# A change to a kernel

A Trainium2 kernel in raw Bass. Each change is traced through the code before it is run; then its result is given, and at the end why.

## The inputs

From the reference program:

~~~python
kernel_name = 'mk_adaln_ffn_d1_seqx_r4_c4f3bc'
~~~

The reference program's inputs, by name, type and shape:

~~~text
x: float32 [8, 256, 512]
cond_2048: float32 [8, 512]
L0_cond_W_ih: float32 [512, 1536]
L0_cond_W_hh: float32 [512, 1536]
L0_cond_b_ih: float32 [1536]
L0_cond_b_hh: float32 [1536]
L0_ffn_w_gate: float32 [512, 8]
L0_ffn_w_gate_up: float32 [8, 512, 512]
L0_ffn_w_down: float32 [8, 256, 512]
L0_ffn_w_sh_gate_up: float32 [512, 2048]
L0_ffn_w_sh_down: float32 [1024, 512]
~~~

## The kernel

This version passes the check below. Parts that the changes do not touch are left out, as marked.

~~~python
from contextlib import ExitStack
import numpy as np
import concourse.bass as bass
from concourse import mybir
ALU = mybir.AluOpType
ACT = mybir.ActivationFunctionType
AX = mybir.AxisListType
F32 = mybir.dt.float32
F16 = mybir.dt.float16
U32 = mybir.dt.uint32
U8 = mybir.dt.uint8
P = 128
B, T, D = 8, 256, 512
KC = 4
E = 8
TB = 32
NBLK = T // TB
N = TB * B
SUB = 16
CH = 2048
NCHUNK = 24
A_SH = 2.0 ** -64
A_RT = 2.0 ** -74
CB = 1024.0
QUOTA = 4300.0
QUOTA_F = 3150.0
CATCH_UP = 3600.0
WINDOW_0 = 2300.0
WINDOW = 2000.0
WINDOW_A = 2600.0
EARLY = 9
GU_MAX = (0, 2, 4, 6, 8, 10, 12)
NEV = 4
BLOCKS = [(32 * k, 32) for k in range(7)] + [(224, 16), (240, 16)]
class Flow:
    def __init__(self, nc, ctx):
        self.nc, self.ctx = nc, ctx
        self.q = {k: [] for k in ("pe", "dve", "act", "sp")}
        self.count = {}
        self.sems = {}
    def sem(self, name):
        self.sems[name] = self.ctx.enter_context(self.nc.semaphore(name))
        self.count[name] = 0
        return name
    def op(self, eng, fn, waits=(), post=None, by=1):
        if post is not None:
            self.count[post] += by
        self.q[eng].append((tuple(w for w in waits if w is not None), fn, post, by))
        return (post, self.count[post]) if post is not None else None
    def play(self, eng, e):
        met = {}
        for waits, fn, post, by in self.q[eng]:
            need = {}
            for s, v in waits:
                need[s] = max(need.get(s, 0), v)
            for s, v in need.items():
# ... lines 57 to 62 left out
def adaln_ffn(nc, x, h0, wih, whh, bih, bhh, wr, wgu, wd, ident, iota, y):
    with ExitStack() as ctx:
        f = Flow(nc, ctx)
        def psum(name):
            return ctx.enter_context(nc.psum_tensor(name, [P, 512], F32))
        arena = ctx.enter_context(nc.sbuf_tensor("arena", [P, 212800], U8))
        gi_d = nc.dram_tensor("gi_scratch", [NBLK, P, 12, N], F32)
        def view(off, n, dt):
            size = 2 if dt == F16 else 4
            return arena[:, off:off + n * size].bitcast(dt)
# ... lines 73 to 76 left out
        SHIFT = 2
        W_HH, W_GU, W_D = 0, 12, 60
        W_IH = 72
        X_MAX = W_GU + SHIFT + 16
        D_MAX = W_GU + SHIFT + 32
        U0 = 87 * CH
        def raw(slot, n):
            return view(slot * CH, n * 512, F32)
        def half(slot, part):
            return view(slot * CH + part * 1024, 512, F16)
# ... lines 87 to 90 left out
        xp_raw = U0 + 20480
        XS = [U0 + 4096, U0 + 24576]
        ev = [view(o, 256, F32) for o in (71 * CH, 71 * CH + 1024, 86 * CH, 86 * CH + 1024)]
        X = [view(o, 256, F32) for o in (U0 + 24576, U0 + 25600, 86 * CH)]
        AH = [view(o, 512, F16).rearrange("p (s n) -> p s n", s=2) for o in (U0 + 26624, U0 + 27648, 86 * CH + 1024)]
        g0 = U0 + 28672
        Tt = view(g0, 576, F32).rearrange("p (f m) -> p f m", f=12)
        g0 += 2304
        Hs, zh, qq, zc, nc1 = [view(g0 + 128 * k, 32, F32) for k in range(5)]
        h0f = qq
# ... lines 101 to 104 left out
        idf = view(c0, 128, F32)
        idh = view(c0 + 512, 128, F16)
        sc = view(c0 + 768, 32, F32)
        iot = view(c0 + 896, 8, F32)
        bi = view(c0 + 928, 12, F32)
        bh = view(c0 + 976, 12, F32)
        bs = view(c0 + 1024, 12, F32)
        wr_h = view(c0 + 1072, 64, F16).rearrange("p (s n) -> p s n", s=2)
        hst = [view(c0 + 1200 + 256 * k, 128, F16).rearrange("p (c q n) -> p c q n", q=4, c=KC) for k in range(2)]
        mx = view(c0 + 1712, 48, F32)
        gcol = view(c0 + 1904, 16, F32)
        rt = view(c0 + 1968, 128, F32)
        wr_raw = rt[:, 0:32]
        cmb = view(c0 + 2480, 32, F16).rearrange("p (t s e) -> p t s e", t=2, s=2)
        idx = view(c0 + 2544, 16, U32)
        assert c0 + 2608 <= 212800
        for n_ in ("ld_a", "ld_x0", "ld_x1", "ld_ih0", "ld_ih1", "ld_hh0", "ld_hh1", "ld_e0", "ld_e1", "ld_l0", "ld_l1",
                   *(f"ld_gu{q}" for q in range(6)), *(f"ld_d{q}" for q in range(3)), "ld_gi0",
                   "ld_gi1", "ld_xy", "ld_xp", "st_y", "prep_v", "prep_a", "prep_p", "gi_p", "gi_a",
                   "gru_p", "gru_v", "gru_a", "ffn_p", "ffn_v", "ffn_a"):
            f.sem(n_)
        for k in range(NEV):
            f.sem(f"st_gi{k}")
        def ld(out, in_, post, *waits):
            return f.op("sp", lambda e: e.dma_start(out, in_), waits, post, 16)
        def pv(fn, *waits):
            return f.op("dve", fn, waits, "prep_v")
        def pa(fn, *waits):
            return f.op("act", fn, waits, "prep_a")
        def col(k):
            return sc[:, k:k + 1]
        (PX0, PIH, PHH, PR, PH, PX, PGU, PD) = range(8)
        SX0, SIH, SHH, SR, SH_, SX, SGU, SD = range(8, 16)
        (C_SH, C_TR, C_TN, C_GI, C_GI0, C_IR, C_MIR, C_TG, C_OUT, C_T0, C_T1) = range(16, 27)
        def piece(w, dst, first, n, sem, *waits):
            return ld(raw(dst, n), w[:, 512 * first:512 * (first + n)], sem, *waits)
        v_xp, v_xs, v_gi_piece, v_st = {}, {}, {}, {}
        def load_xp(p):
            v_xp[p] = ld(view(xp_raw, 1024, F32), x[:, 1024 * p:1024 * (p + 1)], "ld_xp", v_xs.get(p - 1))
        load_xp(0)
        v_ihl = [piece(wih, W_IH + SHIFT + 6 * q, 6 * q, 6, f"ld_ih{q}") for q in range(2)]
        for out, src in ((idf, ident), (h0f, h0), (wr_raw, wr), (iot, iota), (bi, bih), (bh, bhh)):
            v_a = f.op("act", lambda e, out=out, src=src: e.dma_start(out, src), (), "ld_a", 16)
        v_hhl = [piece(whh, W_HH + SHIFT + 6 * q, 6 * q, 6, f"ld_hh{q}") for q in range(2)]
        v_xl = [piece(x, X_MAX + 7 * q, 2 + 7 * q, 7, f"ld_x{q}") for q in range(2)]
        def rowmax(out, in_, *waits):
            return pv(lambda e: e.tensor_reduce(out, in_, AX.X, ALU.max, apply_absolute_value=True), *waits)
        def rowsum(out, in_, *waits):
            return pa(lambda e: e.activation(in_, in_, ACT.Abs, accum_out=out), *waits)
        def spread(k0, nk, *dep):
            v = f.op("pe", lambda e: e.matmul(psM[0:nk, 0:128], gcol[:, k0:k0 + nk], idf[:, :], start=True, stop=True),
                     (*dep, v_a), "prep_p")
            v = pv(lambda e: e.tensor_reduce(mx[0:nk, 40:41], psM[0:nk, 0:128], AX.X, ALU.max), v)
            v = f.op("pe", lambda e: e.matmul(psM[:, 0:nk], mx[0:nk, 40:41].broadcast_to([nk, 128]), idf[0:nk, 0:nk],
                                              start=True, stop=True), (v,), "prep_p")
            return pv(lambda e: e.tensor_scalar(sc[:, k0:k0 + nk], psM[:, 0:nk], 2.0 ** -40, None, ALU.max), v)
        def floors(k0, nk, v):
            bits = sc[:, k0:k0 + nk].bitcast(U32)
            v = pv(lambda e: e.tensor_scalar(bits, bits, 0x7F800000, None, ALU.bitwise_and), v)
            v = pv(lambda e: e.reciprocal(sc[:, 8 + k0:8 + k0 + nk], sc[:, k0:k0 + nk]), v)
            return pv(lambda e: e.tensor_scalar(sc[:, 8 + k0:8 + k0 + nk], sc[:, 8 + k0:8 + k0 + nk],
                                                2.0 ** 14, None, ALU.mult), v)
        def prod(out, a, b, k, v):
            return pv(lambda e: e.scalar_tensor_tensor(out=col(out), in0=col(a), scalar=k, in1=col(b),
                                                       op0=ALU.mult, op1=ALU.mult), v)
        v_z = [pv(lambda e, k=k: e.memset(hst[k], 0.0)) for k in range(2)][-1]
        v_x0 = rowmax(gcol[:, PX0:PX0 + 1], view(xp_raw, 1024, F32), v_xp[0])
        v = rowmax(mx[:, 41:42], raw(W_IH + SHIFT, 6), v_ihl[0])
        v_ihm = pa(lambda e: e.activation(raw(W_D + 1, 6), raw(W_IH + SHIFT + 6, 6), ACT.Abs, accum_out=mx[:, 42:43]), v_ihl[1])
        v = rowmax(gcol[:, PIH:PIH + 1], mx[:, 41:43], v, v_ihm)
        v = spread(PX0, 2, v)
        v_sc = floors(PX0, 2, v)
        def split(src, hi, lo, scale, *waits):
            v = pa(lambda e: e.activation(hi, src, ACT.Copy, scale=scale), *waits)
            return pv(lambda e: e.scalar_tensor_tensor(out=lo, in0=src, scalar=scale, in1=hi,
                                                       op0=ALU.mult, op1=ALU.subtract), v)
        def split_row(base, n, scale, dep, v):
            old = [v] * SHIFT
            for k in range(n):
                old.append(split(raw(base + SHIFT + k, 1), half(base + k, 0), half(base + k, 1), scale, dep(k), old[k]))
                yield old[-1]
        def x_raw(k):
            return view(xp_raw + CH * k, 512, F32)
        def x_half(p, k, part):
            return view(XS[p % 2] + CH * k + 1024 * part, 512, F16)
        for k in range(2):
            v_xs[0] = split(x_raw(k), x_half(0, k, 0), x_half(0, k, 1), col(SX0), v_xp[0], v_sc)
        load_xp(1)
        v_ihs = list(split_row(W_IH, 12, col(SIH), lambda k: v_ihl[k // 6], v_sc))
        v_late = [piece(wd, D_MAX + 8 * q, EARLY + 8 * q, (8, 7)[q], f"ld_l{q}") for q in range(2)]
        v_gu = {q: piece(wgu, W_GU + SHIFT + 8 * q, 8 * q, 8, f"ld_gu{q}") for q in range(2)}
        v_t0 = prod(C_T0, PX0, PIH, 2.0 ** -28, v_sc)
        v = pv(lambda e: e.tensor_tensor(bs[:, 0:8], bi[:, 0:8], bh[:, 0:8], ALU.add), v_a)
        vb = pv(lambda e: e.tensor_copy(bs[:, 8:12], bi[:, 8:12]), v_a)
        rowmax(gcol[:, PR:PR + 1], wr_raw, v_a)
        rowmax(gcol[:, PH:PH + 1], h0f, v_a)
        v = rowmax(mx[:, 43:44], raw(W_HH + SHIFT, 6), v_hhl[0])
        v_hm = pa(lambda e: e.activation(raw(W_D + 1, 6), raw(W_HH + SHIFT + 6, 6), ACT.Abs, accum_out=mx[:, 44:45]),
                  v_hhl[1], v_ihm)
        v = rowmax(gcol[:, PHH:PHH + 1], mx[:, 43:45], v, v_hm)
        v = spread(PHH, 3, v)
        v = pv(lambda e: e.tensor_scalar(col(PH), col(PH), 1.0, None, ALU.max), v)
        v_s2 = v = floors(PHH, 3, v)
        v_cs = prod(C_SH, SHH, SH_, 1.0, v)
        v_tn = prod(C_TN, PHH, PH, 2.0 ** -28, v)
        v = pv(lambda e: e.tensor_scalar(bs, bs, col(C_SH), None, ALU.mult), v_cs, vb)
        v_bias = {0: prod(C_GI0, C_T0, C_SH, 1.0, v_cs)}
        c3 = lambda a: a.rearrange("p (c b) -> p c b", b=B)
        class Splits:
            def __init__(self, n, aps, scale, dep, start, done):
                self.n, self.aps, self.scale, self.dep, self.done = n, aps, scale, dep, done
                self.low = [start] * SHIFT
                self.high = []
            def ahead(self):
                k = len(self.high)
                if k < self.n and k < len(self.low) and self.dep(k) is not None:
                    src, hi, _ = self.aps(k)
                    self.high.append(pa(lambda e: e.activation(hi, src, ACT.Copy, scale=self.scale),
                                        self.dep(k), self.low[k], *v_gus))
                    return True
            def follow(self):
                k = len(self.low) - SHIFT
                src, hi, lo = self.aps(k)
                self.low.append(pv(lambda e: e.scalar_tensor_tensor(out=lo, in0=src, scalar=self.scale, in1=hi,
                                                                    op0=ALU.mult, op1=ALU.subtract), self.high[k]))
                self.done(k, self.low[-1])
            def ready(self):
                return len(self.low) - SHIFT < len(self.high)
            def over(self):
                return len(self.low) - SHIFT == self.n
        def in_place(base):
            return lambda k: (raw(base + SHIFT + k, 1), half(base + k, 0), half(base + k, 1))
        PROD = ((0, 0), (0, 1), (1, 0))
        act_now = []
        late_dve = []
        ew = []
        work = []
        act_work = []
        gi_ps = [psU[0], psU[1], *psD]
        v_ev, v_evs = {}, {}
        def input_gates(p):
            while p not in v_xs:
                yield None
            for fc in range(12):
                n = 12 * p + fc
                ps = gi_ps[n % 6][:, 0:N]
                while n >= 6 and n - 6 not in v_ev:
                    yield None
                for c in range(KC):
                    for i, (px, pw) in enumerate(PROD):
                        w_ap = half(W_IH + fc // 4 * 4 + c, pw)[:, (fc % 4) * 128:(fc % 4) * 128 + 128]
                        x_ap = x_half(p, c // 2, px)[:, (c % 2) * 256:(c % 2) * 256 + 256]
                        st, sp_ = (c == 0 and i == 0), (c == KC - 1 and i == 2)
                        r = f.op("pe", lambda e, ps=ps, w_ap=w_ap, x_ap=x_ap, st=st, sp_=sp_:
                                 e.matmul(ps, w_ap, x_ap, start=st, stop=sp_),
                                 (v_ihs[fc // 4 * 4 + 3], v_xs[p], v_ev.get(n - 6)) if st else (), "gi_p" if sp_ else None)
                        yield 109.0
                def evacuate(n=n, fc=fc, ps=ps, r=r):
                    if p == 0:
                        o_ap, i_ap, free = gi_2[:, :, fc], ps.rearrange("p (s n) -> p s n", s=2), None
                    else:
                        o_ap, i_ap, free = ev[n % NEV], ps, v_evs.get(n - NEV)
                    cg = col(C_GI if p else C_GI0)
                    v_ev[n] = f.op("act", lambda e: e.activation(o_ap, i_ap, ACT.Identity, bias=bs[:, fc:fc + 1], scale=cg),
                                   (r, v_bias[min(p, 1)], free), "gi_a")
                    if p:
                        v_evs[n] = ld(gi_d[p, :, fc, :], ev[n % NEV], f"st_gi{n % NEV}", v_ev[n])
                        v_st.setdefault(p, []).append(v_evs[n])
                act_now.append(evacuate)
            v_gi_piece[p] = r
            if p + 2 < NBLK:
                split_x(p + 2)
            if p == NBLK - 1:
                while len(v_st.get(p, ())) < 12:
                    yield None
                stored = [w for q in v_st.values() for w in q]
                while not v_gus:
                    yield None
                for q in range(3):
                    v_d[q] = piece(wd, W_D + SHIFT + EARLY + 5 * q, EARLY + 5 * q, 5, f"ld_d{q}", r, *v_gus, *stored)
                v_gi_read.extend((v_ev[12 * NBLK - 1], r, *stored[-4:]))
                load_xy(0)
        v_d, v_gus, v_gs, v_ds = {}, [], {}, {}
        v_gil, v_xyl, v_xys = {}, {}, {}
        def load_gi(s, free):
            off = (s * SUB * B) % N
            p = (s * SUB * B) // N
            assert len(v_st[p]) == 12
            v_gil[s] = ld(gi[s % 2], gi_d[p, :, :, off:off + SUB * B], f"ld_gi{s % 2}", *v_st[p], free)
        def load_xy(b):
            v_xyl[b] = ld(xy[:, :, 0:BLOCKS[b][1] * B], of_tokens(x, b), "ld_xy", v_xys.get(b - 1, v_xs[NBLK - 1]))
        def of_tokens(a, b):
            t0, nt = BLOCKS[b]
            q, o = t0 // TB, (t0 % TB) * B
            return a[:, 1024 * q:1024 * (q + 1)].rearrange("p (c n) -> p c n", c=KC)[:, :, o:o + nt * B]
        splits = []
        junk = raw(W_GU, 2)
        bounds, v_sums, v_maxs = [], [], []
        v_early = []
        def split_x(p):
            def done(k, v):
                if k == 1:
                    v_xs[p] = v
                    if p + 1 < NBLK:
                        load_xp(p + 1)
            splits.insert(0, Splits(2, lambda k: (x_raw(k), x_half(p, k, 0), x_half(p, k, 1)), col(SX),
                                    lambda k: v_xp.get(p), v_gi_piece[p - 2] if p > 1 else v_sx[0], done))
        def bound(k, of, *waits):
            v_sums.append(pa(lambda e: e.activation(junk[:, 0:of.shape[-1]], of, ACT.Abs, accum_out=mx[:, k:k + 1]),
                             v_sums[-1], *waits))
            bounded(k)
        def bounded(k):
            bounds.append(k)
            if len(bounds) == 37:
                scales()
        def stages(k0, c0_, c1_, then):
            got = {}
            def s1():
                v = rowmax(gcol[:, k0:k0 + 1], mx[:, c0_:c1_], v_sums[-1], v_maxs[-1])
                got["p"] = f.op("pe", lambda e: e.matmul(psM[0:1, 0:128], gcol[:, k0:k0 + 1], idf[:, :],
                                                         start=True, stop=True), (v, v_a), "prep_p")
            def s2():
                v = pv(lambda e: e.tensor_reduce(mx[0:1, 40:41], psM[0:1, 0:128], AX.X, ALU.max), got["p"])
                got["p"] = f.op("pe", lambda e: e.matmul(psM[:, 0:1], mx[0:1, 40:41].broadcast_to([1, 128]), idf[0:1, 0:1],
                                                         start=True, stop=True), (v,), "prep_p")
            def s3():
                v = pv(lambda e: e.tensor_scalar(sc[:, k0:k0 + 1], psM[:, 0:1], 2.0 ** -40, None, ALU.max), got["p"])
                then(floors(k0, 1, v))
            work.extend([(300, s1), (300, s2), (1200, s3)])
        def scales():
            def done(k, v):
                if k % 4 == 3:
                    v_gs[k // 4] = v
                if k == 47:
                    v_gus.append(v)
            def then_gu(v):
                v = prod(C_TG, PGU, PH, 2.0 ** -29, v)
                splits.append(Splits(48, in_place(W_GU), col(SGU), lambda k: v_gu[k // 8], v, done))
            def then_d(v):
                v = prod(C_T0, PGU, PH, 2.0 ** 3, v)
                v = prod(C_T1, C_T0, C_T0, 1.0, v)
                v = prod(C_OUT, PD, C_T1, 2.0 ** -13, v)
                splits.append(Splits(24, in_place(W_D), col(SD), of_d, v, v_ds.__setitem__))
            def of_d(k):
                if k < EARLY:
                    return v_early[k // 5] if v_gus else None
                return v_d.get((k - EARLY) // 5)
            stages(PGU, 0, 24, then_gu)
            stages(PD, 24, 37, then_d)
        gv = lambda fn, *w: f.op("dve", fn, w, "gru_v")
        ga = lambda fn, *w: f.op("act", fn, w, "gru_a")
        h03 = c3(h0f)
        v = pv(lambda e: e.tensor_scalar(hst[1][:, :, 0], h03, col(SH_), None, ALU.mult), v_s2, v_z)
        vh = pv(lambda e: e.tensor_scalar(Hs, h0f, col(SH_), None, ALU.mult), v_s2)
        vn = pv(lambda e: e.memset(nc1, -0.5))
        v_h0 = pv(lambda e: e.tensor_tensor(hst[1][:, :, 2], c3(Hs), hst[1][:, :, 0], ALU.subtract), v, vh)
        pv(lambda e: e.tensor_scalar(bh, bh, col(C_SH), None, ALU.mult), v_cs)
        pv(lambda e: e.tensor_scalar(nc1, nc1, col(SH_), None, ALU.mult), vn)
        v_tr = pv(lambda e: e.tensor_scalar(col(C_TR), col(C_TN), 0.5, None, ALU.mult), v_tn)
        v_bn = pv(lambda e: e.tensor_copy(Tt[:, 8:12, 32:40],
                                          bh[:, 8:12].rearrange("p (c o) -> p c o", o=1).broadcast_to([P, KC, B])), v_tr)
        state = {"lo": v_h0, "H": v_bn, "zh": None}
        whv = [[view((W_HH + c * 3) * CH, 3 * 1024, F16)
                .rearrange("p (g s c k) -> p g s c k", g=3, s=2, c=KC)[:, :, part] for part in range(2)]
               for c in range(KC)]
        v_hb_free = {}
        block_of = [b for b, (t0, n) in enumerate(BLOCKS) for _ in range(n)]
        Tin = Tt.rearrange("p f (i m) -> p f m i", i=3)
        U3 = c3(Uv)
        Ur, Uz, Un = Uv[:, 0:32], Uv[:, 32:64], Uv[:, 64:96]
        def gt_of(t):
            return gi[t // SUB % 2][:, :, (t % SUB) * B:(t % SUB) * B + B]
        def place_gates(t, *waits):
            return ga(lambda e: e.activation(Tt[:, 0:8, 32:40], gt_of(t)[:, 0:8], ACT.Copy), v_gil[t // SUB], *waits)
        def step_pe(t):
            prev = hst[(t + 1) % 2]
# ... lines 381 to 394 left out
        def step(t, v_mm):
            b = block_of[t]
            tl = t - BLOCKS[b][0]
            s = t // SUB
            gt = gt_of(t)
            new = hst[t % 2]
            t_r = gv(lambda e: e.transpose(Tt[:, 0:4, 0:32], psG[:, 0:128].rearrange("p (f m) -> p f m", m=32)), v_mm)
            t_zn = gv(lambda e: e.transpose(Tt[:, 4:12, 0:32], psG[:, 128:384].rearrange("p (f m) -> p f m", m=32)),
                      state["placed"])
            r_r = gv(lambda e: e.tensor_reduce(U3[:, 0:4], Tin[:, 0:4, 0:B], AX.X, ALU.add), t_r)
            s_r = ga(lambda e: e.activation(Ur, Ur, ACT.Tanh, scale=col(C_TR)), r_r)
            r_zn = gv(lambda e: e.tensor_reduce(U3[:, 4:12], Tin[:, 4:12, 0:B], AX.X, ALU.add), t_zn)
            s_z = ga(lambda e: e.activation(Uz, Uz, ACT.Tanh, scale=col(C_TR)), r_zn)
            q_ = gv(lambda e: e.scalar_tensor_tensor(out=qq, in0=Ur, scalar=1.0, in1=Un, op0=ALU.add, op1=ALU.mult),
                    s_r, r_zn)
            w_ = gv(lambda e: e.scalar_tensor_tensor(out=c3(qq), in0=c3(qq), scalar=0.5, in1=gt[:, 8:12, :],
                                                     op0=ALU.mult, op1=ALU.add), q_)
            s_n = ga(lambda e: e.activation(qq, qq, ACT.Tanh, scale=col(C_TN)), w_)
            zc_ = gv(lambda e: e.scalar_tensor_tensor(out=zc, in0=Uz, scalar=-1.0, in1=nc1, op0=ALU.add, op1=ALU.mult),
                     s_z)
            zh_ = gv(lambda e: e.scalar_tensor_tensor(out=zh, in0=Uz, scalar=1.0, in1=Hs, op0=ALU.add, op1=ALU.mult),
                     state["H"])
            m_ = gv(lambda e: e.tensor_tensor(zc, zc, qq, ALU.mult), s_n, zc_)
            if t + 1 < T:
                state["placed"] = place_gates(t + 1)
            while act_now:
                act_now.pop(0)()
            h_ = gv(lambda e: e.scalar_tensor_tensor(out=Hs, in0=zh, scalar=0.5, in1=zc, op0=ALU.mult, op1=ALU.add), m_)
            hi_ = gv(lambda e: e.scalar_tensor_tensor(out=new[:, :, 0], in0=c3(zh), scalar=0.5, in1=c3(zc),
                                                      op0=ALU.mult, op1=ALU.add))
            lo_ = gv(lambda e: e.tensor_tensor(new[:, :, 2], c3(Hs), new[:, :, 0], ALU.subtract), hi_)
            state["H"], state["lo"] = h_, lo_
            dst = hb[b % 2][:, :, :, tl * B:tl * B + B].rearrange("p s c n -> p c s n")
            src = new.rearrange("p c (s z) n -> p c s z n", s=2)[:, :, :, 0]
            free = v_gi_piece[NBLK - 2] if b == 1 else v_hb_free.get(b - 2)
            state["kept"] = ga(lambda e: e.activation(dst, src, ACT.Copy), lo_, free)
            if (t + 1) % SUB == 0 and s + 2 < T // SUB:
                load_gi(s + 2, w_)
# ... lines 433 to 442 left out
        def fv(fn, *w):
            return f.op("dve", fn, w, "ffn_v")
        def fa(fn, *w):
            return f.op("act", fn, w, "ffn_a")
        def ffn(b, v_h):
# ... lines 448 to 450 left out
            current_nt[0] = nt
            def mm_(out, l_ap, r_ap, st, sp_, waits, post):
                return f.op("pe", lambda e: e.matmul(out, l_ap, r_ap, start=st, stop=sp_), waits,
                            "ffn_p" if post else None)
            for tc in range(ntc):
# ... lines 456 to 468 left out
            TC = (slice(0, 8), slice(8, 16))[:ntc]
            def router_1():
                for o in TC:
                    v = fv(lambda e, o=o: e.max(m8[:, o], lg[:, o]), v_lg)
                v = fv(lambda e: e.tensor_scalar(sm[:, 0:ntc], pair(m8)[:, :, 0], col(C_MIR), None, ALU.mult), v)
                for k, o in enumerate(TC):
                    a = fa(lambda e, k=k, o=o: e.activation(pr[:, o], lg[:, o], ACT.Exp, bias=sm[:, k:k + 1],
                                                            scale=col(C_IR), accum_out=sm[:, 2 + k:3 + k]), v)
                route["a"] = a
            def router_2():
                v = fv(lambda e: e.reciprocal(sm[:, 4:4 + ntc], sm[:, 2:2 + ntc]), route["a"])
                for k, o in enumerate(TC):
                    v = fv(lambda e, k=k, o=o: e.tensor_scalar(pr[:, o], pr[:, o], sm[:, 4 + k:5 + k], None, ALU.mult), v)
                for o in TC:
                    vm = fv(lambda e, o=o: e.max(p8[:, o], pr[:, o]), v)
                for o in TC:
                    vi = fv(lambda e, o=o: e.max_index(ix[:, o], p8[:, o], pr[:, o]), vm)
                route["s"] = fv(lambda e: e.tensor_tensor(sm[:, 6:6 + ntc], pair(p8)[:, :, 0], pair(p8)[:, :, 1], ALU.add), vm)
                route["i"] = fv(lambda e: e.tensor_copy(fi, ix), vi)
# ... lines 488 to 506 left out
            def unit_cb(i):
                e_ = i // 2
                for tc in range(ntc):
                    for s in range(2):
# ... lines 511 to 517 left out
                        yield 60.0
            def unit_gu(n_, i):
                k = turn[0] % 2
                while turn[0] - 2 >= gone[0]:
# ... lines 522 to 537 left out
                return r
            def elementwise(n_, i, r):
                k, x_ = turn[0] % 2, turn[0] % 3
                turn[0] += 1
# ... lines 542 to 544 left out
                def gate():
                    got["a"] = fa(lambda e: e.activation(t_, g, ACT.Tanh, scale=col(C_TG)), r, v_x_free[x_], *v_gi_read)
                def up():
# ... lines 548 to 563 left out
                    late_dve.append(low)
                def low():
                    v = fv(lambda e: e.tensor_tensor(a_[:, 1], t_, a_[:, 0], ALU.subtract), got["hi"])
                    v_x_free[x_] = v
                    done[n_] = (v, x_)
                act_now.append(gate)
                ew.append(up)
            def unit_down(n_, i):
                while n_ not in done or (n_, i) and (i - 16) % 24 not in v_ds:
                    yield None
# ... lines 574 to 584 left out
                    def finish():
                        for hc in range(4):
                            v = fv(lambda e, hc=hc: e.scalar_tensor_tensor(
                                out=xy[:, hc, 0:nt], in0=psD[hc][:, 0:nt], scalar=col(C_OUT), in1=xy[:, hc, 0:nt],
                                op0=ALU.mult, op1=ALU.add), r, v_xyl[b])
                            v_d_free[hc] = v
                        v_xys[b] = ld(of_tokens(y, b), xy[:, :, 0:nt], "st_y", v)
                        if b + 1 < len(BLOCKS):
                            load_xy(b + 1)
                        finished[0] = b
# ... lines 595 to 611 left out
            while finished[0] != b:
                yield None
        def late_ok(n_):
            return not ew
        def do_work(budget, a_budget=WINDOW_A):
            if ew:
                while ew and budget > 0:
                    ew.pop(0)()
                    budget -= 1700 if current_nt[0] == N else 1000
            elif late_dve:
                late_dve.pop(0)()
                budget -= 500
            for q in splits:
                while q.ready() and budget > 0:
                    q.follow()
                    budget -= 680
            splits[:] = [q for q in splits if not q.over()]
            while work and budget > 0:
                c, fn = work.pop(0)
                fn()
                budget -= c
                if fn.__name__ in ("s1", "s2"):
                    break
            for q in splits:
                while q.ahead():
                    a_budget -= 560
            while act_work and a_budget > 0:
                c, fn = act_work.pop(0)
                fn()
                a_budget -= c
# ... lines 642 to 644 left out
        def fill(budget):
            while budget > 0:
                if current[0] is None:
                    if not blocks:
                        return
                    current[0] = blocks.pop(0)
                    begun.add(len(begun) - NBLK + 1)
                c = next(current[0], "end")
                if c == "end":
                    current[0] = None
                    continue
                if c is None:
                    return
                budget -= c
        v_gi_read = []
        x_sums, v_hhs = [], []
        gates_0 = input_gates(0)
        def next_gates():
            for _ in gates_0:
                if act_now:
                    break
            while act_now:
                act_now.pop(0)()
        def sum_x(k):
            x_sums.append(rowsum(mx[:, k:k + 1], raw(X_MAX + 2 * k, 2), v_xl[2 * k // 7], v_xl[(2 * k + 1) // 7]))
        for k in range(7):
            next_gates()
            sum_x(k)
        hh_split = split_row(W_HH, 12, col(SHH), lambda k: v_hhl[k // 6], v_s2)
        for k in range(12):
            v_hh_k = next(hh_split)
            if k % 2 == 1:
                next_gates()
        v_hhs.append(v_hh_k)
        v_gu.update({q: piece(wgu, W_GU + SHIFT + 8 * q, 8 * q, 8, f"ld_gu{q}", x_sums[-1]) for q in range(2, 3)})
        v = rowmax(gcol[:, PX:PX + 1], mx[:, 0:7], x_sums[-1])
        v = spread(PX, 1, v)
        v_sx = [floors(PX, 1, v)]
        v = prod(C_T0, PX, PIH, 2.0 ** -28, v_sx[0])
        v_bias[1] = prod(C_GI, C_T0, C_SH, 1.0, v)
        prod(C_IR, PR, PH, 2.0 ** -28, v_s2)
        prod(C_MIR, PR, PH, -(2.0 ** -28), v_s2)
        v = pv(lambda e: e.tensor_scalar(wr_h[:, 0], wr_raw, col(SR), None, ALU.mult), v_s2)
        pv(lambda e: e.tensor_copy(idh, idf), v_a)
        v_small = pv(lambda e: e.scalar_tensor_tensor(out=wr_h[:, 1], in0=wr_raw, scalar=col(SR), in1=wr_h[:, 0],
                                                      op0=ALU.mult, op1=ALU.subtract), v)
        v_gil[0] = v_gil[1] = v_ev[11]
        state["placed"] = place_gates(0)
        split_x(1)
        v_sums.append(v_sx[0])
        def bound_late(k):
            bound(24 + k, raw(D_MAX + 2 * k, 2 if k < 7 else 1), v_late[2 * k // 8])
        def bound_gu(k):
            bound(k, raw(W_GU + SHIFT + 2 * k, 2), v_gu[k // 4])
        def bound_early(k):
            bound(32 + k, raw(W_D + SHIFT + 2 * k, 2 if k < 4 else 1), v_early[2 * k // 5],
                  v_early[min(2 * k + 1, EARLY - 1) // 5])
        def max_gu(k):
            v_maxs.append(rowmax(mx[:, k:k + 1], raw(W_GU + SHIFT + 2 * k, 2), v_gu[k // 4], v_sx[0]))
            bounded(k)
        def load_gu(q, *waits):
            v_gu[q] = piece(wgu, W_GU + SHIFT + 8 * q, 8 * q, 8, f"ld_gu{q}", *waits)
        def load_early(q):
            v_early.append(piece(wd, W_D + SHIFT + 5 * q, 5 * q, (5, 4)[q], f"ld_e{q}", v_hm))
        loads = [lambda: load_gu(3, x_sums[-1]), lambda: load_early(0), lambda: load_early(1)]
        def late_bounded():
            v = v_sums[-1]
            loads.extend([lambda: load_gu(4, v), lambda: load_gu(5, v)])
        for k in range(8):
            act_work.append((950, lambda k=k: bound_late(k)))
        act_work.append((0, late_bounded))
        for k in range(24):
            if k in GU_MAX:
                work.append((1150, lambda k=k: max_gu(k)))
            else:
                act_work.append((950, lambda k=k: bound_gu(k)))
        for k in range(5):
            act_work.append((950, lambda k=k: bound_early(k)))
        do_work(0.0)
        blocks += [input_gates(p) for p in range(1, NBLK)]
        for t in range(T):
            b = block_of[t]
            while t == BLOCKS[b][0] and b >= 2 and b - 2 not in v_hb_free:
                fill(2700.0)
                while act_now:
                    act_now.pop(0)()
                do_work(2500.0)
            v_mm = step_pe(t)
            while t == BLOCKS[1][0] and NBLK - 2 not in v_gi_piece:
                fill(2700.0)
                while act_now:
                    act_now.pop(0)()
                do_work(2500.0)
            fill(QUOTA if t < TB else (CATCH_UP if b - 1 not in begun else QUOTA_F))
            step(t, v_mm)
            if loads:
                loads.pop(0)()
            do_work(WINDOW_0 if t < TB else WINDOW)
            if t + 1 == BLOCKS[b][0] + BLOCKS[b][1]:
                blocks.append(ffn(b, state["kept"]))
        while blocks or current[0] is not None or work or ew or late_dve or splits:
            fill(2700.0)
            while act_now:
                act_now.pop(0)()
            do_work(2500.0)
        block = ctx.enter_context(nc.Block())
        @block.sync
        def _(e):
            f.play("sp", e)
            for s in ("st_y", *(f"st_gi{k}" for k in range(NEV))):
                e.wait_ge(f.sems[s], f.count[s])
        @block.tensor
        def _(e):
            f.play("pe", e)
        @block.vector
        def _(e):
            f.play("dve", e)
        @block.scalar
        def _(e):
            f.play("act", e)
def kernel(x, cond_2048, L0_cond_W_ih, L0_cond_W_hh, L0_cond_b_ih, L0_cond_b_hh, L0_ffn_w_gate,
# ... lines 766 to 769 left out
    def rows(w):
        k, m = w.shape
        return np.asarray(w).reshape(k // 128, 128, m).transpose(1, 0, 2)
# ... lines 773 to 789 left out
    args = [nc.dram_tensor(n, a.shape, mybir.dt.from_np(a.dtype), kind="ExternalInput").ap()
            for n, a in arrays.items()]
    out = nc.dram_tensor("y", (128, 8192), F32, kind="ExternalOutput").ap()
# ... lines 793 to 797 left out
~~~

## The check

Each version is built for the chip and then run in the instruction-level simulator with its race detector on. The run must end, and the outputs must be finite and agree with the reference within bounds. A version can fail by a data race, a semaphore race, a deadlock, NaN or inf, wrong values, a read of memory that it has not written, or a refusal by the build. The simulator fills memory that was never written with NaN and refuses most reads of bytes that still belong to an earlier tile.

## Change 1, to the kernel above

~~~diff
--- before.py
+++ after.py
@@ -22,14 +22,13 @@
 A_SH = 2.0 ** -64
 A_RT = 2.0 ** -74
 CB = 1024.0
-QUOTA = 4300.0
+QUOTA = 3700.0
 QUOTA_F = 3150.0
 CATCH_UP = 3600.0
-WINDOW_0 = 2300.0
+WINDOW_0 = 2500.0
 WINDOW = 2000.0
 WINDOW_A = 2600.0
 EARLY = 9
-GU_MAX = (0, 2, 4, 6, 8, 10, 12)
 NEV = 4
 BLOCKS = [(32 * k, 32) for k in range(7)] + [(224, 16), (240, 16)]
 class Flow:
@@ -118,7 +117,7 @@
         cmb = view(c0 + 2480, 32, F16).rearrange("p (t s e) -> p t s e", t=2, s=2)
         idx = view(c0 + 2544, 16, U32)
         assert c0 + 2608 <= 212800
-        for n_ in ("ld_a", "ld_x0", "ld_x1", "ld_ih0", "ld_ih1", "ld_hh0", "ld_hh1", "ld_e0", "ld_e1", "ld_l0", "ld_l1",
+        for n_ in ("ld_i", "ld_a", "ld_x0", "ld_x1", "ld_ih0", "ld_ih1", "ld_hh0", "ld_hh1", "ld_e0", "ld_e1", "ld_l0", "ld_l1",
                    *(f"ld_gu{q}" for q in range(6)), *(f"ld_d{q}" for q in range(3)), "ld_gi0",
                    "ld_gi1", "ld_xy", "ld_xp", "st_y", "prep_v", "prep_a", "prep_p", "gi_p", "gi_a",
                    "gru_p", "gru_v", "gru_a", "ffn_p", "ffn_v", "ffn_a"):
@@ -133,27 +132,27 @@
             return f.op("act", fn, waits, "prep_a")
         def col(k):
             return sc[:, k:k + 1]
-        (PX0, PIH, PHH, PR, PH, PX, PGU, PD) = range(8)
-        SX0, SIH, SHH, SR, SH_, SX, SGU, SD = range(8, 16)
-        (C_SH, C_TR, C_TN, C_GI, C_GI0, C_IR, C_MIR, C_TG, C_OUT, C_T0, C_T1) = range(16, 27)
+        (PX0, PIH, PHH, PR, PH, PX1, PX, PGU, PD) = range(9)
+        SX0, SIH, SHH, SR, SH_, SX1, SX, SGU, SD = range(10, 19)
+        (C_SH, C_TR, C_TN, C_GI0, C_GI1, C_GI, C_IR, C_MIR, C_TG, C_OUT, C_T0, C_T1) = range(20, 32)
         def piece(w, dst, first, n, sem, *waits):
             return ld(raw(dst, n), w[:, 512 * first:512 * (first + n)], sem, *waits)
         v_xp, v_xs, v_gi_piece, v_st = {}, {}, {}, {}
         def load_xp(p):
             v_xp[p] = ld(view(xp_raw, 1024, F32), x[:, 1024 * p:1024 * (p + 1)], "ld_xp", v_xs.get(p - 1))
+        v_i = ld(idf, ident, "ld_i")
         load_xp(0)
         v_ihl = [piece(wih, W_IH + SHIFT + 6 * q, 6 * q, 6, f"ld_ih{q}") for q in range(2)]
-        for out, src in ((idf, ident), (h0f, h0), (wr_raw, wr), (iot, iota), (bi, bih), (bh, bhh)):
-            v_a = f.op("act", lambda e, out=out, src=src: e.dma_start(out, src), (), "ld_a", 16)
         v_hhl = [piece(whh, W_HH + SHIFT + 6 * q, 6 * q, 6, f"ld_hh{q}") for q in range(2)]
-        v_xl = [piece(x, X_MAX + 7 * q, 2 + 7 * q, 7, f"ld_x{q}") for q in range(2)]
+        for out, src in ((h0f, h0), (wr_raw, wr), (iot, iota), (bi, bih), (bh, bhh)):
+            v_a = ld(out, src, "ld_a")
         def rowmax(out, in_, *waits):
             return pv(lambda e: e.tensor_reduce(out, in_, AX.X, ALU.max, apply_absolute_value=True), *waits)
         def rowsum(out, in_, *waits):
             return pa(lambda e: e.activation(in_, in_, ACT.Abs, accum_out=out), *waits)
         def spread(k0, nk, *dep):
             v = f.op("pe", lambda e: e.matmul(psM[0:nk, 0:128], gcol[:, k0:k0 + nk], idf[:, :], start=True, stop=True),
-                     (*dep, v_a), "prep_p")
+                     (*dep, v_i), "prep_p")
             v = pv(lambda e: e.tensor_reduce(mx[0:nk, 40:41], psM[0:nk, 0:128], AX.X, ALU.max), v)
             v = f.op("pe", lambda e: e.matmul(psM[:, 0:nk], mx[0:nk, 40:41].broadcast_to([nk, 128]), idf[0:nk, 0:nk],
                                               start=True, stop=True), (v,), "prep_p")
@@ -161,8 +160,8 @@
         def floors(k0, nk, v):
             bits = sc[:, k0:k0 + nk].bitcast(U32)
             v = pv(lambda e: e.tensor_scalar(bits, bits, 0x7F800000, None, ALU.bitwise_and), v)
-            v = pv(lambda e: e.reciprocal(sc[:, 8 + k0:8 + k0 + nk], sc[:, k0:k0 + nk]), v)
-            return pv(lambda e: e.tensor_scalar(sc[:, 8 + k0:8 + k0 + nk], sc[:, 8 + k0:8 + k0 + nk],
+            v = pv(lambda e: e.reciprocal(sc[:, 10 + k0:10 + k0 + nk], sc[:, k0:k0 + nk]), v)
+            return pv(lambda e: e.tensor_scalar(sc[:, 10 + k0:10 + k0 + nk], sc[:, 10 + k0:10 + k0 + nk],
                                                 2.0 ** 14, None, ALU.mult), v)
         def prod(out, a, b, k, v):
             return pv(lambda e: e.scalar_tensor_tensor(out=col(out), in0=col(a), scalar=k, in1=col(b),
@@ -190,25 +189,13 @@
         for k in range(2):
             v_xs[0] = split(x_raw(k), x_half(0, k, 0), x_half(0, k, 1), col(SX0), v_xp[0], v_sc)
         load_xp(1)
-        v_ihs = list(split_row(W_IH, 12, col(SIH), lambda k: v_ihl[k // 6], v_sc))
+        v_xl = [piece(x, X_MAX + 6 * q, 4 + 6 * q, 6, f"ld_x{q}") for q in range(2)]
+        ih_split = split_row(W_IH, 12, col(SIH), lambda k: v_ihl[k // 6], v_sc)
+        v_ihs = {k: next(ih_split) for k in range(8)}
         v_late = [piece(wd, D_MAX + 8 * q, EARLY + 8 * q, (8, 7)[q], f"ld_l{q}") for q in range(2)]
         v_gu = {q: piece(wgu, W_GU + SHIFT + 8 * q, 8 * q, 8, f"ld_gu{q}") for q in range(2)}
         v_t0 = prod(C_T0, PX0, PIH, 2.0 ** -28, v_sc)
-        v = pv(lambda e: e.tensor_tensor(bs[:, 0:8], bi[:, 0:8], bh[:, 0:8], ALU.add), v_a)
-        vb = pv(lambda e: e.tensor_copy(bs[:, 8:12], bi[:, 8:12]), v_a)
-        rowmax(gcol[:, PR:PR + 1], wr_raw, v_a)
-        rowmax(gcol[:, PH:PH + 1], h0f, v_a)
-        v = rowmax(mx[:, 43:44], raw(W_HH + SHIFT, 6), v_hhl[0])
-        v_hm = pa(lambda e: e.activation(raw(W_D + 1, 6), raw(W_HH + SHIFT + 6, 6), ACT.Abs, accum_out=mx[:, 44:45]),
-                  v_hhl[1], v_ihm)
-        v = rowmax(gcol[:, PHH:PHH + 1], mx[:, 43:45], v, v_hm)
-        v = spread(PHH, 3, v)
-        v = pv(lambda e: e.tensor_scalar(col(PH), col(PH), 1.0, None, ALU.max), v)
-        v_s2 = v = floors(PHH, 3, v)
-        v_cs = prod(C_SH, SHH, SH_, 1.0, v)
-        v_tn = prod(C_TN, PHH, PH, 2.0 ** -28, v)
-        v = pv(lambda e: e.tensor_scalar(bs, bs, col(C_SH), None, ALU.mult), v_cs, vb)
-        v_bias = {0: prod(C_GI0, C_T0, C_SH, 1.0, v_cs)}
+        v_bias = {}
         c3 = lambda a: a.rearrange("p (c b) -> p c b", b=B)
         class Splits:
             def __init__(self, n, aps, scale, dep, start, done):
@@ -220,7 +207,7 @@
                 if k < self.n and k < len(self.low) and self.dep(k) is not None:
                     src, hi, _ = self.aps(k)
                     self.high.append(pa(lambda e: e.activation(hi, src, ACT.Copy, scale=self.scale),
-                                        self.dep(k), self.low[k], *v_gus))
+                                        *self.dep(k), self.low[k]))
                     return True
             def follow(self):
                 k = len(self.low) - SHIFT
@@ -241,7 +228,7 @@
         work = []
         act_work = []
         gi_ps = [psU[0], psU[1], *psD]
-        v_ev, v_evs = {}, {}
+        v_ev, v_evs, made = {}, {}, []
         def input_gates(p):
             while p not in v_xs:
                 yield None
@@ -264,13 +251,14 @@
                         o_ap, i_ap, free = gi_2[:, :, fc], ps.rearrange("p (s n) -> p s n", s=2), None
                     else:
                         o_ap, i_ap, free = ev[n % NEV], ps, v_evs.get(n - NEV)
-                    cg = col(C_GI if p else C_GI0)
+                    cg = col((C_GI0, C_GI1, C_GI)[min(p, 2)])
                     v_ev[n] = f.op("act", lambda e: e.activation(o_ap, i_ap, ACT.Identity, bias=bs[:, fc:fc + 1], scale=cg),
-                                   (r, v_bias[min(p, 1)], free), "gi_a")
+                                   (r, v_bias[min(p, 2)], free), "gi_a")
                     if p:
                         v_evs[n] = ld(gi_d[p, :, fc, :], ev[n % NEV], f"st_gi{n % NEV}", v_ev[n])
                         v_st.setdefault(p, []).append(v_evs[n])
                 act_now.append(evacuate)
+                made.append(n)
             v_gi_piece[p] = r
             if p + 2 < NBLK:
                 split_x(p + 2)
@@ -299,7 +287,7 @@
             return a[:, 1024 * q:1024 * (q + 1)].rearrange("p (c n) -> p c n", c=KC)[:, :, o:o + nt * B]
         splits = []
         junk = raw(W_GU, 2)
-        bounds, v_sums, v_maxs = [], [], []
+        bounds, v_xsums, v_sums, v_maxs, v_sx = [], [], [], [], []
         v_early = []
         def split_x(p):
             def done(k, v):
@@ -307,11 +295,23 @@
                     v_xs[p] = v
                     if p + 1 < NBLK:
                         load_xp(p + 1)
-            splits.insert(0, Splits(2, lambda k: (x_raw(k), x_half(p, k, 0), x_half(p, k, 1)), col(SX),
-                                    lambda k: v_xp.get(p), v_gi_piece[p - 2] if p > 1 else v_sx[0], done))
+            def dep(k):
+                if p in v_xp and (p == 1 or v_sx):
+                    return (v_xp[p], v_s2) if p == 1 else (v_xp[p], v_sx[0], v_gi_piece[p - 2])
+            splits.insert(0, Splits(2, lambda k: (x_raw(k), x_half(p, k, 0), x_half(p, k, 1)), col(SX1 if p == 1 else SX),
+                                    dep, None, done))
+        def sum_x(k):
+            v_xsums.append(pa(lambda e: e.activation(raw(X_MAX + 2 * k, 2), raw(X_MAX + 2 * k, 2), ACT.Abs,
+                                                     accum_out=mx[:, 41 + k:42 + k]), v_xl[k // 3], v_s2))
+            if k == 5:
+                stages(PX, 41, 47, then_x)
+        def then_x(v):
+            v_sx.append(v)
+            v = prod(C_T0, PX, PIH, 2.0 ** -28, v)
+            v_bias[2] = prod(C_GI, C_T0, C_SH, 1.0, v)
         def bound(k, of, *waits):
             v_sums.append(pa(lambda e: e.activation(junk[:, 0:of.shape[-1]], of, ACT.Abs, accum_out=mx[:, k:k + 1]),
-                             v_sums[-1], *waits))
+                             v_sums[-1] if v_sums else None, *waits))
             bounded(k)
         def bounded(k):
             bounds.append(k)
@@ -320,9 +320,9 @@
         def stages(k0, c0_, c1_, then):
             got = {}
             def s1():
-                v = rowmax(gcol[:, k0:k0 + 1], mx[:, c0_:c1_], v_sums[-1], v_maxs[-1])
+                v = rowmax(gcol[:, k0:k0 + 1], mx[:, c0_:c1_], *(q[-1] for q in (v_xsums, v_sums, v_maxs) if q))
                 got["p"] = f.op("pe", lambda e: e.matmul(psM[0:1, 0:128], gcol[:, k0:k0 + 1], idf[:, :],
-                                                         start=True, stop=True), (v, v_a), "prep_p")
+                                                         start=True, stop=True), (v, v_i), "prep_p")
             def s2():
                 v = pv(lambda e: e.tensor_reduce(mx[0:1, 40:41], psM[0:1, 0:128], AX.X, ALU.max), got["p"])
                 got["p"] = f.op("pe", lambda e: e.matmul(psM[:, 0:1], mx[0:1, 40:41].broadcast_to([1, 128]), idf[0:1, 0:1],
@@ -339,31 +339,19 @@
                     v_gus.append(v)
             def then_gu(v):
                 v = prod(C_TG, PGU, PH, 2.0 ** -29, v)
-                splits.append(Splits(48, in_place(W_GU), col(SGU), lambda k: v_gu[k // 8], v, done))
+                splits.append(Splits(48, in_place(W_GU), col(SGU), lambda k: (v_gu[k // 8],), v, done))
             def then_d(v):
                 v = prod(C_T0, PGU, PH, 2.0 ** 3, v)
                 v = prod(C_T1, C_T0, C_T0, 1.0, v)
                 v = prod(C_OUT, PD, C_T1, 2.0 ** -13, v)
                 splits.append(Splits(24, in_place(W_D), col(SD), of_d, v, v_ds.__setitem__))
             def of_d(k):
-                if k < EARLY:
-                    return v_early[k // 5] if v_gus else None
-                return v_d.get((k - EARLY) // 5)
+                if v_gus and (k < EARLY or v_d):
+                    return v_gus[0], v_early[k // 5] if k < EARLY else v_d[(k - EARLY) // 5]
             stages(PGU, 0, 24, then_gu)
             stages(PD, 24, 37, then_d)
         gv = lambda fn, *w: f.op("dve", fn, w, "gru_v")
         ga = lambda fn, *w: f.op("act", fn, w, "gru_a")
-        h03 = c3(h0f)
-        v = pv(lambda e: e.tensor_scalar(hst[1][:, :, 0], h03, col(SH_), None, ALU.mult), v_s2, v_z)
-        vh = pv(lambda e: e.tensor_scalar(Hs, h0f, col(SH_), None, ALU.mult), v_s2)
-        vn = pv(lambda e: e.memset(nc1, -0.5))
-        v_h0 = pv(lambda e: e.tensor_tensor(hst[1][:, :, 2], c3(Hs), hst[1][:, :, 0], ALU.subtract), v, vh)
-        pv(lambda e: e.tensor_scalar(bh, bh, col(C_SH), None, ALU.mult), v_cs)
-        pv(lambda e: e.tensor_scalar(nc1, nc1, col(SH_), None, ALU.mult), vn)
-        v_tr = pv(lambda e: e.tensor_scalar(col(C_TR), col(C_TN), 0.5, None, ALU.mult), v_tn)
-        v_bn = pv(lambda e: e.tensor_copy(Tt[:, 8:12, 32:40],
-                                          bh[:, 8:12].rearrange("p (c o) -> p c o", o=1).broadcast_to([P, KC, B])), v_tr)
-        state = {"lo": v_h0, "H": v_bn, "zh": None}
         whv = [[view((W_HH + c * 3) * CH, 3 * 1024, F16)
                 .rearrange("p (g s c k) -> p g s c k", g=3, s=2, c=KC)[:, :, part] for part in range(2)]
                for c in range(KC)]
@@ -659,39 +647,61 @@
         v_gi_read = []
         x_sums, v_hhs = [], []
         gates_0 = input_gates(0)
-        def next_gates():
+        def next_gates(k):
             for _ in gates_0:
-                if act_now:
+                if len(made) > k:
                     break
-            while act_now:
-                act_now.pop(0)()
-        def sum_x(k):
-            x_sums.append(rowsum(mx[:, k:k + 1], raw(X_MAX + 2 * k, 2), v_xl[2 * k // 7], v_xl[(2 * k + 1) // 7]))
-        for k in range(7):
-            next_gates()
-            sum_x(k)
+        for k in range(4):
+            next_gates(k)
+        rowmax(gcol[:, PR:PR + 1], wr_raw, v_a)
+        rowmax(gcol[:, PH:PH + 1], h0f, v_a)
+        v = rowmax(mx[:, 43:44], raw(W_HH + SHIFT, 6), v_hhl[0])
+        v_hm = pa(lambda e: e.activation(raw(W_D + 1, 6), raw(W_HH + SHIFT + 6, 6), ACT.Abs, accum_out=mx[:, 44:45]),
+                  v_hhl[1], v_ihm)
+        v = rowmax(gcol[:, PHH:PHH + 1], mx[:, 43:45], v, v_hm)
+        rowmax(gcol[:, PX1:PX1 + 1], view(xp_raw, 1024, F32), v_xp[1])
+        v = spread(PHH, 4, v)
+        v = pv(lambda e: e.tensor_scalar(col(PH), col(PH), 1.0, None, ALU.max), v)
+        v_s2 = v = floors(PHH, 4, v)
+        v_cs = prod(C_SH, SHH, SH_, 1.0, v)
+        v_tn = prod(C_TN, PHH, PH, 2.0 ** -28, v)
+        v = pv(lambda e: e.tensor_tensor(bs[:, 0:8], bi[:, 0:8], bh[:, 0:8], ALU.add), v_a)
+        v = pv(lambda e: e.tensor_copy(bs[:, 8:12], bi[:, 8:12]), v_a)
+        v = pv(lambda e: e.tensor_scalar(bs, bs, col(C_SH), None, ALU.mult), v_cs, v)
+        v_bias[0] = prod(C_GI0, C_T0, C_SH, 1.0, v_cs)
+        for k in range(8, 12):
+            v_ihs[k] = next(ih_split)
         hh_split = split_row(W_HH, 12, col(SHH), lambda k: v_hhl[k // 6], v_s2)
         for k in range(12):
+            act_now.pop(0)()
+            if k < 8:
+                next_gates(k + 4)
             v_hh_k = next(hh_split)
-            if k % 2 == 1:
-                next_gates()
         v_hhs.append(v_hh_k)
-        v_gu.update({q: piece(wgu, W_GU + SHIFT + 8 * q, 8 * q, 8, f"ld_gu{q}", x_sums[-1]) for q in range(2, 3)})
-        v = rowmax(gcol[:, PX:PX + 1], mx[:, 0:7], x_sums[-1])
-        v = spread(PX, 1, v)
-        v_sx = [floors(PX, 1, v)]
-        v = prod(C_T0, PX, PIH, 2.0 ** -28, v_sx[0])
-        v_bias[1] = prod(C_GI, C_T0, C_SH, 1.0, v)
+        h03 = c3(h0f)
+        v = pv(lambda e: e.tensor_scalar(hst[1][:, :, 0], h03, col(SH_), None, ALU.mult), v_s2, v_z)
+        vh = pv(lambda e: e.tensor_scalar(Hs, h0f, col(SH_), None, ALU.mult), v_s2)
+        vn = pv(lambda e: e.memset(nc1, -0.5))
+        v_h0 = pv(lambda e: e.tensor_tensor(hst[1][:, :, 2], c3(Hs), hst[1][:, :, 0], ALU.subtract), v, vh)
+        pv(lambda e: e.tensor_scalar(bh, bh, col(C_SH), None, ALU.mult), v_cs)
+        pv(lambda e: e.tensor_scalar(nc1, nc1, col(SH_), None, ALU.mult), vn)
+        v_tr = pv(lambda e: e.tensor_scalar(col(C_TR), col(C_TN), 0.5, None, ALU.mult), v_tn)
+        v_bn = pv(lambda e: e.tensor_copy(Tt[:, 8:12, 32:40],
+                                          bh[:, 8:12].rearrange("p (c o) -> p c o", o=1).broadcast_to([P, KC, B])), v_tr)
+        state = {"lo": v_h0, "H": v_bn, "zh": None}
+        for _ in gates_0:
+            pass
+        v = prod(C_T0, PX1, PIH, 2.0 ** -28, v_bias[0])
+        v_bias[1] = prod(C_GI1, C_T0, C_SH, 1.0, v)
+        split_x(1)
         prod(C_IR, PR, PH, 2.0 ** -28, v_s2)
         prod(C_MIR, PR, PH, -(2.0 ** -28), v_s2)
         v = pv(lambda e: e.tensor_scalar(wr_h[:, 0], wr_raw, col(SR), None, ALU.mult), v_s2)
-        pv(lambda e: e.tensor_copy(idh, idf), v_a)
+        pv(lambda e: e.tensor_copy(idh, idf), v_i)
         v_small = pv(lambda e: e.scalar_tensor_tensor(out=wr_h[:, 1], in0=wr_raw, scalar=col(SR), in1=wr_h[:, 0],
                                                       op0=ALU.mult, op1=ALU.subtract), v)
         v_gil[0] = v_gil[1] = v_ev[11]
         state["placed"] = place_gates(0)
-        split_x(1)
-        v_sums.append(v_sx[0])
         def bound_late(k):
             bound(24 + k, raw(D_MAX + 2 * k, 2 if k < 7 else 1), v_late[2 * k // 8])
         def bound_gu(k):
@@ -700,24 +710,23 @@
             bound(32 + k, raw(W_D + SHIFT + 2 * k, 2 if k < 4 else 1), v_early[2 * k // 5],
                   v_early[min(2 * k + 1, EARLY - 1) // 5])
         def max_gu(k):
-            v_maxs.append(rowmax(mx[:, k:k + 1], raw(W_GU + SHIFT + 2 * k, 2), v_gu[k // 4], v_sx[0]))
+            v_maxs.append(rowmax(mx[:, k:k + 1], raw(W_GU + SHIFT + 2 * k, 2), v_gu[k // 4]))
             bounded(k)
         def load_gu(q, *waits):
             v_gu[q] = piece(wgu, W_GU + SHIFT + 8 * q, 8 * q, 8, f"ld_gu{q}", *waits)
         def load_early(q):
             v_early.append(piece(wd, W_D + SHIFT + 5 * q, 5 * q, (5, 4)[q], f"ld_e{q}", v_hm))
-        loads = [lambda: load_gu(3, x_sums[-1]), lambda: load_early(0), lambda: load_early(1)]
+        loads = [lambda: load_gu(2, v_xsums[-1]), lambda: load_gu(3, v_xsums[-1]), lambda: load_early(0), lambda: load_early(1)]
         def late_bounded():
             v = v_sums[-1]
             loads.extend([lambda: load_gu(4, v), lambda: load_gu(5, v)])
+        for k in range(6):
+            act_work.append((950, lambda k=k: sum_x(k)))
         for k in range(8):
             act_work.append((950, lambda k=k: bound_late(k)))
         act_work.append((0, late_bounded))
         for k in range(24):
-            if k in GU_MAX:
-                work.append((1150, lambda k=k: max_gu(k)))
-            else:
-                act_work.append((950, lambda k=k: bound_gu(k)))
+            work.append((1150, lambda k=k: max_gu(k)))
         for k in range(5):
             act_work.append((950, lambda k=k: bound_early(k)))
         do_work(0.0)
@@ -737,7 +746,7 @@
                 do_work(2500.0)
             fill(QUOTA if t < TB else (CATCH_UP if b - 1 not in begun else QUOTA_F))
             step(t, v_mm)
-            if loads:
+            if loads and bounds:
                 loads.pop(0)()
             do_work(WINDOW_0 if t < TB else WINDOW)
             if t + 1 == BLOCKS[b][0] + BLOCKS[b][1]:
~~~

### Trace

1. Hunks in diff order.
 - Constants: `QUOTA`, `WINDOW_0` retuned, `GU_MAX` removed.
 - Semaphores: `ld_i` added.
 - Columns of `sc`: nine P columns, S columns from 10, C columns from 20; `floors` offset 10.
 - Loads: ident goes to `ld_i` on sp; the five small loads move from act to sp; the x pieces become six per half, starting at piece 4.
 - W_ih split: eight rows early, four late. The W_hh/bias preparation block is moved later.
 - `Splits`: `dep` returns a tuple, and the `*v_gus` wait goes.
 - `evacuate`: three scales. `made` counts gates.
 - `split_x`, `sum_x`, `then_x`: new dependences; sums go to `mx` 41..46.
 - `next_gates(k)`, the prologue order, and `spread(PHH, 4, v)` with a new PX1 maximum.
 - `max_gu` takes all 24 pieces; `loads` gains `load_gu(2)` and waits for `bounds`.

2. Do the `sc` columns fit? P is 0..8, S is 10..18, and `floors` writes 10+k0, so PX1=5 gives SX1=15 and PD=8 gives SD=18. C is 20..31 and `sc = view(c0 + 768, 32, F32)` holds 32. PH=4 and PX1=5 are contiguous after PHH=2 and PR=3, so `spread(PHH, 4, v)` covers columns 2..5. The indices are right.

3. Who loads `idf` and the small tensors? `v_i` is the only increment of `ld_i`, value 16. `v_a` is the last of five loads on `ld_a`, value 80, the full count. Readers of `idf` now wait on `v_i` (`spread`, `stages`, the `idh` copy). Readers of wr_raw, h0f, bi and bh wait on `v_a` or on something after it. Closed.

4. Can the gate generator spin? It yields None while `n - 6 not in v_ev`, and `next_gates` would loop for ever on that. The first four calls finish gates 0..3 and start gate 4, which needs `v_ihs[7]`, present. Trip k=0 of the W_hh loop pops evacuation 0 and finishes gate 4. Trip k=1 pops evacuation 1 and starts gate 6, needing `v_ev[0]`, present. Trip k=3 starts gate 8, needing `v_ev[2]` and `v_ihs[11]`, present. Trip k=7 finishes gate 11. Twelve pops match twelve evacuations. No spin.

5. Does `load_gu(2, v_xsums[-1])` overwrite x slots too early? X_MAX=30, sums use slots 30..41, and gu pieces 2 and 3 go to 30..37 and 38..45. At `do_work(0.0)` the two highs of block 1 take 1120 of 2600, then sums 0 and 1 run. At t=0 two follows take 1360 of 2500, `max_gu(0)` fills `bounds`, and sums 2, 3, 4 run. At t=1 the load is queued with sum 4 as its wait, which covers slots 30..37. Sum 5 follows at t=1, and `load_gu(3)` at t=2 sees it. These loads are ordered.

6. Is `v_gu[4]` in the dict when `max_gu(16)` is issued? Three maxima per step give k=16 at t=6. `bound_late` ends at t=3, `late_bounded` runs at t=4, and `load_gu(4)` is popped at t=5, `load_gu(5)` at t=6. Present in time.

7. Is anything lost with `*v_gus`? W_D halves start in slot 60, which gu raw piece 46 occupies. `of_d` now returns `v_gus[0]` with the piece load, so that wait stays for the D splits.

8. `junk` is slots 12 and 13, which the last W_hh raw rows also occupy, and `bound` no longer waits on `v_sx`. The first bound comes on act at t=1, after `s_r` of step 0, which waits `r_r` on dve, queued after the W_hh lows. `r_r` waits `t_r`, which waits the matmuls; `step_pe` is left out, but the dve queue position and its strict FIFO with these semaphore waits make this a weak suspect only.

9. The moved preparation block. Its lines are:
 `v = rowmax(gcol[:, PHH:PHH + 1], mx[:, 43:45], v, v_hm)`
 `rowmax(gcol[:, PX1:PX1 + 1], view(xp_raw, 1024, F32), v_xp[1])`
 `v = spread(PHH, 4, v)`.
 `pv` posts one `prep_v` increment per call. Let the PHH maximum have count m. The PX1 maximum has count m+1, and its return value is dropped. So `v` is still (prep_v, m).

10. What does the first matmul in `spread` wait for? `(*dep, v_i)` is (prep_v, m) and (ld_i, 16). It reads `gcol[:, k0:k0 + nk]`, columns 2..5. Column 5 is PX1, whose writer posts m+1. Could another wait order it? On pe the earlier instructions are gate matmuls with waits on `v_ihs`, `v_xs[0]` and evacuations, all below m. `ld_i` is the ident load. The next wait on dve is the `tensor_reduce` in `spread`, which depends on the matmul, not the reverse. So no edge leads from the PX1 maximum to the matmul.

11. PR and PH are safe: both maxima precede PHH, so count m includes them. PX1 is the only column outside. The Trainium skill's overview page says engines run in parallel and synchronize only through semaphores, and calls unsynced concurrent access a real hazard. Here pe may start as soon as m is reached, while dve still has to stream 1024 fp32 per partition; no schedule is needed to make the pair unordered.

12. Consequence: column 5 was never written before, so the matmul likely takes NaN fill there, and SX1 and block 1 would be spoiled. The unordered read and write of the same bytes of `gcol` is the cause and comes first.

13. Weighing: the columns, loads, generator and slots trace closed. The PX1 write against the pe read is unordered on every schedule. NaN or an unwritten read could be the label if the simulator stops at the read, but the race detector names this pair. The forecast is a data race.

Verdict before the run: it fails with a data race (chance of passing: 4 in 100).

### Result

The version read memory that it had not written, or went out of bounds.

~~~text
RuntimeError: Attempt to read data for sbuf tensor arena (id: 6) accessed memory that's partially uninitialized
~~~

## Trying a fix

Steps 9 to 12 found it. The partially uninitialized read of `arena` fits the first `spread(PHH, 4, v)` matmul taking `gcol` columns 2 to 5 before column 5, PX1, is written. The repair must make that matmul wait for count m+1, so the PX1 maximum's return value goes into `v`.

~~~diff
--- before.py
+++ after.py
@@ -660,5 +660,5 @@
                   v_hhl[1], v_ihm)
         v = rowmax(gcol[:, PHH:PHH + 1], mx[:, 43:45], v, v_hm)
-        rowmax(gcol[:, PX1:PX1 + 1], view(xp_raw, 1024, F32), v_xp[1])
+        v = rowmax(gcol[:, PX1:PX1 + 1], view(xp_raw, 1024, F32), v_xp[1])
         v = spread(PHH, 4, v)
         v = pv(lambda e: e.tensor_scalar(col(PH), col(PH), 1.0, None, ALU.max), v)
~~~

Count m+1 on `prep_v` is reached only after the PHH, PR, PH and PX1 maxima have all posted, so all four columns are written before the matmul. No semaphore count changes. The new wait rests on `v_xp[1]`, whose load needs only `v_xs[0]`, issued earlier, so it closes no cycle. The left-out lines, `step_pe` among them, could still hide a second ordering fault, but the printed slots, columns and load order agree. Chance of passing: 88 in 100.

The patched version passed the check.

The run confirms that holding the matmul of `spread` until the PX1 maximum has posted removes the failure; the patched version was not run on a chip. The patch cures the fault. It gives up only the overlap of that matmul with the PX1 maximum, which was the fault itself. Issuing the PX1 maximum before the PHH maximum, so that count m covers it, would be another place to mend.

## Why change 1 failed

The rule that decides the case comes from the Trainium skill's architecture overview: engines run in parallel and synchronize only through semaphores. Before the change, `spread(PHH, 3, v)` read columns 2 to 4, and the PHH maximum, whose value it was given, came last of their three writers. PX had its own `spread(PX, 1, v)`, given the PX maximum's own value. A chip could be harmed too: the matmul could take stale bytes, and PX1's scale `SX1` could then be wrong (not run).

The trace in hindsight. Steps 9 to 12 reach the cause. Step 13 goes wrong: "the race detector names this pair" was assumed, though the check lists a read of memory that the version has not written as a failure of its own and step 12 had already written "column 5 was never written before". With pe released at m and the PX1 maximum behind its own wait on `v_xp[1]`, the unwritten read was a label to weigh beside the race; the printed code and check showed both facts.

Step 10 also says earlier pe gate matmuls wait on "evacuations". Before this `spread` only gates 0 to 3 and the start of gate 4 are issued, and `v_ev.get(n - 6)` is None for them; their waits are `v_ihs[3]`, `v_ihs[7]` and `v_xs[0]`. It also leaves out the two earlier pe matmuls of `spread(PX0, 2, v)`, whose waits lie below m too. The conclusion stands. The NaN fill that step 12 calls likely was not reached: the simulator stopped at the read.

Step 8 left the reuse of `junk` open as a weak suspect; the patched version keeps those lines, and passed.

To carry over. When a write is inserted between a producer and a multi-column consumer, check that the consumer's waits cover every writer of the columns it reads, by that writer's own count or by one ordered after it. If a skipped column was never written before and the consumer is likely to start before its write begins, forecast an unwritten read ahead of a race report.
